# Four-layer cross-attention kernel under a manual schedule: the queue that issues the SBUF-to-SBUF copy of the grouped layer's queries

A Trainium2 kernel in Tile, reviewed for correctness before it was run.

## The reference

~~~python
import numpy as np
import jax
import jax.numpy as jnp
def _softmax(x, axis=-1):
    return jax.nn.softmax(x, axis=axis)
def _gelu(x):
    return jax.nn.gelu(x, approximate=True)
def _silu(x):
    return jax.nn.silu(x)
def _sigmoid(x):
    return jax.nn.sigmoid(x)
def _layernorm(x, axis=-1, eps=1e-05):
    m = jnp.mean(x, axis=axis, keepdims=True)
    v = jnp.var(x, axis=axis, keepdims=True)
    return (x - m) / jnp.sqrt(v + eps)
def _scatter_add(tgt, idx, src, axis=0):
    return tgt.at[idx].add(src)
def _segment_sum(src, seg, n):
    return jax.ops.segment_sum(src, seg, n)
kernel_name = 'mk_xattn_seq_d4_seqx_r4_cd2310'
def setup_inputs(seed: int=0):
    np.random.seed(seed)
    _w = jnp.asarray
    def _rec_inputs():
        import jax
        import jax.numpy as jnp
        _rk = jax.random.key(seed)
        x = -0.000125 + 0.9999 * jax.random.normal(jax.random.fold_in(_rk, 1), (4, 512, 256), jnp.float32)
        _lenS = 512 - jax.random.randint(jax.random.fold_in(_rk, 7), (4,), 0, max(1, 512 // 4) + 1, jnp.int32)
        _lenS2 = 1024 - jax.random.randint(jax.random.fold_in(_rk, 8), (4,), 0, max(1, 1024 // 4) + 1, jnp.int32)
        _ctx_2048P = jax.random.normal(jax.random.fold_in(_rk, 11), (4, 16, 512), jnp.float32)
        _ctx_2048c = jax.random.dirichlet(jax.random.fold_in(_rk, 511), 0.3 * jnp.ones((16,), jnp.float32), (4, 1024))
        _ctx_2048t = jnp.einsum('bsk,bkd->bsd', _ctx_2048c, _ctx_2048P)
        _ctx_2048t = _ctx_2048t * jax.lax.rsqrt(jnp.mean(jnp.square(_ctx_2048t)) + 1e-12) * 0.953939
        ctx_2048 = 5.36139e-06 + 1.00015 * (_ctx_2048t + 0.3 * jax.random.normal(jax.random.fold_in(_rk, 611), (4, 1024, 512), jnp.float32))
        _validS = jnp.arange(512)[None, :] < _lenS[:, None]
        _validS2 = jnp.arange(1024)[None, :] < _lenS2[:, None]
        _causal = jnp.tril(jnp.ones((512, 512), dtype=bool))
        mask_S_fk1 = jnp.where(_validS[0], 1.0, 0.0).astype(jnp.float32)
        mask_S_fk0 = jnp.where(_validS[0], 0.0, 1.0).astype(jnp.float32)
        return (x, ctx_2048, mask_S_fk1, mask_S_fk0)
    x, ctx_2048, mask_S_fk1, mask_S_fk0 = _rec_inputs()
    def _L0_xattn_setup():
        import jax, jax.numpy as jnp
        import numpy as np
        HEADS = 16
        HEAD_DIM = 64
        SUPPRESS = 20.0
        key = jax.random.key(seed)
        ks = jax.random.split(key, 8)
        B, HW, C, T, CT = (8, 1024, 256, 77, 512)
        inner = HEADS * HEAD_DIM
        scale = 0.02
        return {'hidden_states': jax.random.normal(ks[0], (B, HW, C), jnp.float32), 'encoder_hidden_states': jax.random.normal(ks[1], (B, T, CT), jnp.float32), 'mask_A': (jax.random.uniform(ks[2], (HW,)) > 0.5).astype(jnp.float32), 'mask_B': (jax.random.uniform(ks[3], (HW,)) > 0.5).astype(jnp.float32), 'Wq': jax.random.normal(ks[4], (C, inner), jnp.float32) * scale, 'Wk': jax.random.normal(ks[5], (CT, inner), jnp.float32) * scale, 'Wv': jax.random.normal(ks[6], (CT, inner), jnp.float32) * scale, 'Wo': jax.random.normal(ks[7], (inner, C), jnp.float32) * scale, 'bo': jnp.zeros((C,), jnp.float32), 'token_indices_A': jnp.array([2, 3], dtype=jnp.int64), 'token_indices_B': jnp.array([5, 6], dtype=jnp.int64)}
    _L0_xattn_all = _L0_xattn_setup()
    _L0_xattn_in = {k: v for k, v in _L0_xattn_all.items() if k in ('Wq', 'Wk', 'Wv', 'Wo', 'bo', 'token_indices_A', 'token_indices_B')}
    del _L0_xattn_all
    def _L1_xattn_setup():
        import jax, jax.numpy as jnp
        import numpy as np
        D_MODEL = 256
        N_HEADS = 16
        N_KV_HEADS = 4
        HEAD_DIM = D_MODEL // N_HEADS
        SPEAKER_DIM = 512
        EPS = 1e-05
        def rmsnorm(x, w, eps=EPS):
            xf = x.astype(jnp.float32)
            inv = jax.lax.rsqrt(jnp.mean(xf * xf, axis=-1, keepdims=True) + eps)
            return (xf * inv).astype(x.dtype) * w
        key = jax.random.key(seed)
        ks = jax.random.split(key, 7)
        B, T, S = (4, 512, 128)
        x = jax.random.normal(ks[0], (B, T, D_MODEL), dtype=jnp.float32)
        cond = jax.random.normal(ks[1], (B, S, SPEAKER_DIM), dtype=jnp.float32)
        sq = 0.02
        wq = jax.random.normal(ks[2], (D_MODEL, N_HEADS * HEAD_DIM), dtype=jnp.float32) * sq
        wk = jax.random.normal(ks[3], (SPEAKER_DIM, N_KV_HEADS * HEAD_DIM), dtype=jnp.float32) * sq
        wv = jax.random.normal(ks[4], (SPEAKER_DIM, N_KV_HEADS * HEAD_DIM), dtype=jnp.float32) * sq
        wo = jax.random.normal(ks[5], (N_HEADS * HEAD_DIM, D_MODEL), dtype=jnp.float32) * sq
        norm_w = jnp.ones((D_MODEL,), dtype=jnp.float32)
        return {'x': x, 'cond': cond, 'wq': wq, 'wk': wk, 'wv': wv, 'wo': wo, 'norm_w': norm_w}
    _L1_xattn_all = _L1_xattn_setup()
    _L1_xattn_in = {k: v for k, v in _L1_xattn_all.items() if k in ('wq', 'wk', 'wv', 'wo', 'norm_w')}
    del _L1_xattn_all
    def _L2_xattn_setup():
        import jax, jax.numpy as jnp
        import numpy as np
        HEADS = 16
        HEAD_DIM = 64
        SUPPRESS = 20.0
        key = jax.random.key(seed)
        ks = jax.random.split(key, 8)
        B, HW, C, T, CT = (8, 1024, 256, 77, 512)
        inner = HEADS * HEAD_DIM
        scale = 0.02
        return {'hidden_states': jax.random.normal(ks[0], (B, HW, C), jnp.float32), 'encoder_hidden_states': jax.random.normal(ks[1], (B, T, CT), jnp.float32), 'mask_A': (jax.random.uniform(ks[2], (HW,)) > 0.5).astype(jnp.float32), 'mask_B': (jax.random.uniform(ks[3], (HW,)) > 0.5).astype(jnp.float32), 'Wq': jax.random.normal(ks[4], (C, inner), jnp.float32) * scale, 'Wk': jax.random.normal(ks[5], (CT, inner), jnp.float32) * scale, 'Wv': jax.random.normal(ks[6], (CT, inner), jnp.float32) * scale, 'Wo': jax.random.normal(ks[7], (inner, C), jnp.float32) * scale, 'bo': jnp.zeros((C,), jnp.float32), 'token_indices_A': jnp.array([2, 3], dtype=jnp.int64), 'token_indices_B': jnp.array([5, 6], dtype=jnp.int64)}
    _L2_xattn_all = _L2_xattn_setup()
    _L2_xattn_in = {k: v for k, v in _L2_xattn_all.items() if k in ('Wq', 'Wk', 'Wv', 'Wo', 'bo', 'token_indices_A', 'token_indices_B')}
    del _L2_xattn_all
    def _L3_xattn_setup():
        import jax, jax.numpy as jnp
        import numpy as np
        HEADS = 16
        HEAD_DIM = 64
        SUPPRESS = 20.0
        key = jax.random.key(seed)
        ks = jax.random.split(key, 8)
        B, HW, C, T, CT = (8, 1024, 256, 77, 512)
        inner = HEADS * HEAD_DIM
        scale = 0.02
        return {'hidden_states': jax.random.normal(ks[0], (B, HW, C), jnp.float32), 'encoder_hidden_states': jax.random.normal(ks[1], (B, T, CT), jnp.float32), 'mask_A': (jax.random.uniform(ks[2], (HW,)) > 0.5).astype(jnp.float32), 'mask_B': (jax.random.uniform(ks[3], (HW,)) > 0.5).astype(jnp.float32), 'Wq': jax.random.normal(ks[4], (C, inner), jnp.float32) * scale, 'Wk': jax.random.normal(ks[5], (CT, inner), jnp.float32) * scale, 'Wv': jax.random.normal(ks[6], (CT, inner), jnp.float32) * scale, 'Wo': jax.random.normal(ks[7], (inner, C), jnp.float32) * scale, 'bo': jnp.zeros((C,), jnp.float32), 'token_indices_A': jnp.array([2, 3], dtype=jnp.int64), 'token_indices_B': jnp.array([5, 6], dtype=jnp.int64)}
    _L3_xattn_all = _L3_xattn_setup()
    _L3_xattn_in = {k: v for k, v in _L3_xattn_all.items() if k in ('Wq', 'Wk', 'Wv', 'Wo', 'bo', 'token_indices_A', 'token_indices_B')}
    del _L3_xattn_all
    return {'x': x, 'ctx_2048': ctx_2048, 'mask_S_fk1': mask_S_fk1, 'mask_S_fk0': mask_S_fk0, 'L0_xattn_Wq': _L0_xattn_in['Wq'], 'L0_xattn_Wk': _L0_xattn_in['Wk'], 'L0_xattn_Wv': _L0_xattn_in['Wv'], 'L0_xattn_Wo': _L0_xattn_in['Wo'], 'L0_xattn_bo': _L0_xattn_in['bo'], 'L0_xattn_token_indices_A': _L0_xattn_in['token_indices_A'], 'L0_xattn_token_indices_B': _L0_xattn_in['token_indices_B'], 'L1_xattn_wq': _L1_xattn_in['wq'], 'L1_xattn_wk': _L1_xattn_in['wk'], 'L1_xattn_wv': _L1_xattn_in['wv'], 'L1_xattn_wo': _L1_xattn_in['wo'], 'L1_xattn_norm_w': _L1_xattn_in['norm_w'], 'L2_xattn_Wq': _L2_xattn_in['Wq'], 'L2_xattn_Wk': _L2_xattn_in['Wk'], 'L2_xattn_Wv': _L2_xattn_in['Wv'], 'L2_xattn_Wo': _L2_xattn_in['Wo'], 'L2_xattn_bo': _L2_xattn_in['bo'], 'L2_xattn_token_indices_A': _L2_xattn_in['token_indices_A'], 'L2_xattn_token_indices_B': _L2_xattn_in['token_indices_B'], 'L3_xattn_Wq': _L3_xattn_in['Wq'], 'L3_xattn_Wk': _L3_xattn_in['Wk'], 'L3_xattn_Wv': _L3_xattn_in['Wv'], 'L3_xattn_Wo': _L3_xattn_in['Wo'], 'L3_xattn_bo': _L3_xattn_in['bo'], 'L3_xattn_token_indices_A': _L3_xattn_in['token_indices_A'], 'L3_xattn_token_indices_B': _L3_xattn_in['token_indices_B']}
def reference(x, ctx_2048, mask_S_fk1, mask_S_fk0, L0_xattn_Wq, L0_xattn_Wk, L0_xattn_Wv, L0_xattn_Wo, L0_xattn_bo, L0_xattn_token_indices_A, L0_xattn_token_indices_B, L1_xattn_wq, L1_xattn_wk, L1_xattn_wv, L1_xattn_wo, L1_xattn_norm_w, L2_xattn_Wq, L2_xattn_Wk, L2_xattn_Wv, L2_xattn_Wo, L2_xattn_bo, L2_xattn_token_indices_A, L2_xattn_token_indices_B, L3_xattn_Wq, L3_xattn_Wk, L3_xattn_Wv, L3_xattn_Wo, L3_xattn_bo, L3_xattn_token_indices_A, L3_xattn_token_indices_B):
    import jax
    import jax.numpy as jnp
    def _L0_xattn_ref(hidden_states, encoder_hidden_states, mask_A, mask_B, Wq, Wk, Wv, Wo, bo, token_indices_A, token_indices_B):
        import jax, jax.numpy as jnp
        import numpy as np
        HEADS = 16
        HEAD_DIM = 64
        SUPPRESS = 20.0
        B, HW, C = hidden_states.shape
        T = encoder_hidden_states.shape[1]
        residual = hidden_states
        q = hidden_states @ Wq
        k = encoder_hidden_states @ Wk
        v = encoder_hidden_states @ Wv
        q = q.reshape(B, HW, HEADS, HEAD_DIM).transpose(0, 2, 1, 3)
        k = k.reshape(B, T, HEADS, HEAD_DIM).transpose(0, 2, 1, 3)
        v = v.reshape(B, T, HEADS, HEAD_DIM).transpose(0, 2, 1, 3)
        scale = HEAD_DIM ** (-0.5)
        logits = jnp.einsum('bhqd,bhkd->bhqk', q, k) * scale
        suppress_A_in = 1.0 - mask_A
        suppress_B_in = 1.0 - mask_B
        col_bias = jnp.zeros((HW, T), logits.dtype)
        col_bias = col_bias.at[:, token_indices_A].set((-SUPPRESS * suppress_A_in)[:, None])
        col_bias = col_bias.at[:, token_indices_B].set((-SUPPRESS * suppress_B_in)[:, None])
        logits = logits + col_bias[None, None, :, :]
        probs = jax.nn.softmax(logits, axis=-1)
        out = jnp.einsum('bhqk,bhkd->bhqd', probs, v)
        out = out.transpose(0, 2, 1, 3).reshape(B, HW, HEADS * HEAD_DIM)
        out = out @ Wo + bo
        out = out + residual
        return out
    def _L1_xattn_ref(x, cond, wq, wk, wv, wo, norm_w):
        import jax, jax.numpy as jnp
        import numpy as np
        D_MODEL = 256
        N_HEADS = 16
        N_KV_HEADS = 4
        HEAD_DIM = D_MODEL // N_HEADS
        SPEAKER_DIM = 512
        EPS = 1e-05
        def rmsnorm(x, w, eps=EPS):
            xf = x.astype(jnp.float32)
            inv = jax.lax.rsqrt(jnp.mean(xf * xf, axis=-1, keepdims=True) + eps)
            return (xf * inv).astype(x.dtype) * w
        B, T, _ = x.shape
        S = cond.shape[1]
        n_rep = N_HEADS // N_KV_HEADS
        residual = x
        xn = rmsnorm(x, norm_w)
        q = (xn @ wq).reshape(B, T, N_HEADS, HEAD_DIM)
        k = (cond @ wk).reshape(B, S, N_KV_HEADS, HEAD_DIM)
        v = (cond @ wv).reshape(B, S, N_KV_HEADS, HEAD_DIM)
        qg = q.reshape(B, T, N_KV_HEADS, n_rep, HEAD_DIM)
        scale = 1.0 / np.sqrt(HEAD_DIM).astype(np.float32)
        scores = jnp.einsum('btgrd,bsgd->bgrts', qg, k) * scale
        attn = jax.nn.softmax(scores.astype(jnp.float32), axis=-1).astype(q.dtype)
        out = jnp.einsum('bgrts,bsgd->btgrd', attn, v).reshape(B, T, N_HEADS * HEAD_DIM)
        return residual + out @ wo
    def _L2_xattn_ref(hidden_states, encoder_hidden_states, mask_A, mask_B, Wq, Wk, Wv, Wo, bo, token_indices_A, token_indices_B):
        import jax, jax.numpy as jnp
        import numpy as np
        HEADS = 16
        HEAD_DIM = 64
        SUPPRESS = 20.0
        B, HW, C = hidden_states.shape
        T = encoder_hidden_states.shape[1]
        residual = hidden_states
        q = hidden_states @ Wq
        k = encoder_hidden_states @ Wk
        v = encoder_hidden_states @ Wv
        q = q.reshape(B, HW, HEADS, HEAD_DIM).transpose(0, 2, 1, 3)
        k = k.reshape(B, T, HEADS, HEAD_DIM).transpose(0, 2, 1, 3)
        v = v.reshape(B, T, HEADS, HEAD_DIM).transpose(0, 2, 1, 3)
        scale = HEAD_DIM ** (-0.5)
        logits = jnp.einsum('bhqd,bhkd->bhqk', q, k) * scale
        suppress_A_in = 1.0 - mask_A
        suppress_B_in = 1.0 - mask_B
        col_bias = jnp.zeros((HW, T), logits.dtype)
        col_bias = col_bias.at[:, token_indices_A].set((-SUPPRESS * suppress_A_in)[:, None])
        col_bias = col_bias.at[:, token_indices_B].set((-SUPPRESS * suppress_B_in)[:, None])
        logits = logits + col_bias[None, None, :, :]
        probs = jax.nn.softmax(logits, axis=-1)
        out = jnp.einsum('bhqk,bhkd->bhqd', probs, v)
        out = out.transpose(0, 2, 1, 3).reshape(B, HW, HEADS * HEAD_DIM)
        out = out @ Wo + bo
        out = out + residual
        return out
    def _L3_xattn_ref(hidden_states, encoder_hidden_states, mask_A, mask_B, Wq, Wk, Wv, Wo, bo, token_indices_A, token_indices_B):
        import jax, jax.numpy as jnp
        import numpy as np
        HEADS = 16
        HEAD_DIM = 64
        SUPPRESS = 20.0
        B, HW, C = hidden_states.shape
        T = encoder_hidden_states.shape[1]
        residual = hidden_states
        q = hidden_states @ Wq
        k = encoder_hidden_states @ Wk
        v = encoder_hidden_states @ Wv
        q = q.reshape(B, HW, HEADS, HEAD_DIM).transpose(0, 2, 1, 3)
        k = k.reshape(B, T, HEADS, HEAD_DIM).transpose(0, 2, 1, 3)
        v = v.reshape(B, T, HEADS, HEAD_DIM).transpose(0, 2, 1, 3)
        scale = HEAD_DIM ** (-0.5)
        logits = jnp.einsum('bhqd,bhkd->bhqk', q, k) * scale
        suppress_A_in = 1.0 - mask_A
        suppress_B_in = 1.0 - mask_B
        col_bias = jnp.zeros((HW, T), logits.dtype)
        col_bias = col_bias.at[:, token_indices_A].set((-SUPPRESS * suppress_A_in)[:, None])
        col_bias = col_bias.at[:, token_indices_B].set((-SUPPRESS * suppress_B_in)[:, None])
        logits = logits + col_bias[None, None, :, :]
        probs = jax.nn.softmax(logits, axis=-1)
        out = jnp.einsum('bhqk,bhkd->bhqd', probs, v)
        out = out.transpose(0, 2, 1, 3).reshape(B, HW, HEADS * HEAD_DIM)
        out = out @ Wo + bo
        out = out + residual
        return out
    x = _L0_xattn_ref(x, ctx_2048, mask_S_fk1, mask_S_fk0, L0_xattn_Wq, L0_xattn_Wk, L0_xattn_Wv, L0_xattn_Wo, L0_xattn_bo, L0_xattn_token_indices_A, L0_xattn_token_indices_B)
    x = _L1_xattn_ref(x, ctx_2048, L1_xattn_wq, L1_xattn_wk, L1_xattn_wv, L1_xattn_wo, L1_xattn_norm_w)
    x = _L2_xattn_ref(x, ctx_2048, mask_S_fk1, mask_S_fk0, L2_xattn_Wq, L2_xattn_Wk, L2_xattn_Wv, L2_xattn_Wo, L2_xattn_bo, L2_xattn_token_indices_A, L2_xattn_token_indices_B)
    x = _L3_xattn_ref(x, ctx_2048, mask_S_fk1, mask_S_fk0, L3_xattn_Wq, L3_xattn_Wk, L3_xattn_Wv, L3_xattn_Wo, L3_xattn_bo, L3_xattn_token_indices_A, L3_xattn_token_indices_B)
    return x
_drawn_inputs = setup_inputs
def setup_inputs(seed=0):
    import zlib
    import numpy as np
    out = dict(_drawn_inputs(seed))
    spreads = {'L0_xattn_bo': (0.0, 0.1),
     'L1_xattn_norm_w': (1.0, 0.6),
     'L2_xattn_bo': (0.0, 0.1),
     'L3_xattn_bo': (0.0, 0.1)}
    factors = {'mask_S_fk1': 8.0,
     'mask_S_fk0': 8.0,
     'L0_xattn_Wq': 8.0,
     'L0_xattn_Wk': 8.0,
     'L1_xattn_wq': 8.0,
     'L1_xattn_wk': 8.0,
     'L2_xattn_Wq': 8.0,
     'L2_xattn_Wk': 8.0,
     'L3_xattn_Wq': 8.0,
     'L3_xattn_Wk': 8.0}
    for name, (base, spread) in spreads.items():
        noise = np.random.default_rng([zlib.crc32(name.encode()), seed]).standard_normal(out[name].shape)
        drawn = base * np.exp(spread * noise) if base else spread * noise
        out[name] = jnp.asarray(drawn.astype(out[name].dtype))
    for name, factor in factors.items():
        out[name] = (out[name] * factor).astype(out[name].dtype)
    return out
~~~

## The kernel before

This version deadlocked:

~~~text
DeadlockException: Deadlock detected!
Tile wv_0_1_4_2031 (needed by I-2032, InstDMACopy from kernel.py::290) is waiting for a slot of tag 'wv' of pool 'sb' (bufs=2); all of that tag's slots are held by wv_0_1_3_1831, wv_1_0_0_1835.
If the tiles on a line above must be live at the same time, raise bufs= for their tag or give some of them another tag.
  line 827, in kernel: with _tile.TileContext(nc) as tc:
~~~

~~~python
from contextlib import ExitStack
import concourse.bass as bass
import concourse.tile as tile
from concourse import mybir
from concourse.masks import make_identity
from concourse._compat import with_exitstack
FP = mybir.dt.float32
BF = mybir.dt.bfloat16
I32 = mybir.dt.int32
AF = mybir.ActivationFunctionType
ALU = mybir.AluOpType
AX = mybir.AxisListType
PSUM = bass.MemoryType.PSUM
P = 128
B, S, C = 4, 512, 256
T, CT = 1024, 512
NI = S // P
NT = T // P
KC = C // P
KT = CT // P
EPS = 1e-5
SUPPRESS = 20.0
class Group:
    def __init__(self, **kw):
        self.__dict__.update(kw)
        self.masked = self.l != 1
        self.rows = [slice(64 * j, 64 * (j + 1)) for j in range(2)]
        self.name = f"{self.l}_{self.b}_{self.u}"
def units(b):
    out = []
    for l in range(4):
        for u in range(8):
            out.append(
                Group(l=l, b=b, u=u, p=u, r=u // 2, h=u % 2, first=u == 0, last=u == 7)
            )
    return out
MASKED_TURNS = (
    "00000000111....1111100000000..0011111111000000000000"
    "00111111111111111100000000..001111111100000011111111"
)
GROUPED_TURNS = (
    "...........00000000....11111111....................."
    ".....00000000........11111111......................."
)
def order():
    streams = [units(0) + units(2), units(1) + units(3)]
    steps = []
    for turns in zip(MASKED_TURNS, GROUPED_TURNS):
        steps.append([None if s == "." else streams[int(s)].pop(0) for s in turns])
        assert all(g is None or g.masked == (n == 0) for n, g in enumerate(steps[-1]))
    assert not any(streams)
    return steps
@with_exitstack
def kernel_body(ctx: ExitStack, tc: tile.TileContext, a: dict, out: bass.AP):
    nc = tc.nc
    def pool(name, **kw):
        return ctx.enter_context(tc.tile_pool(name=name, bufs=1, **kw))
    sb = pool("sb")
    ps = pool("ps", space=PSUM)
    def t_(shape, tag, name, bufs=1, dtype=FP):
        return sb.tile(shape, dtype, tag=tag, name=name, bufs=bufs)
    ps_all = ps.tile([P, 4, 1024], FP, tag="ps", name="ps")
    places = [0, 1, 2, 3]
    class Place:
        def __init__(self):
            self.n = places.pop(0)
            self.ap = ps_all[:, self.n, :]
        def back(self):
            places.append(self.n)
    st_all = t_([P, 2, NT + 1, 2 * S], "st", "st")
    def st_slot(n):
        return st_all[:, n // (NT + 1), n % (NT + 1), :]
    ctx.enter_context(tc.manual_schedule())
    ident = t_([P, P], "ident", "ident")
    make_identity(nc, ident)
    ones = t_([P, P], "ones", "ones")
    nc.vector.memset(ones, 1.0)
    eps = t_([P, 1], "eps", "eps")
    nc.vector.memset(eps, EPS)
    sel = t_([P, 4, 32], "sel", "sel")
    nc.vector.tensor_copy(
        sel, ident.rearrange("p (g d) -> p g d", d=32)[:, :, 16:17].to_broadcast([P, 4, 32])
    )
    row16 = t_([P, 2], "row16", "row16")
    nc.vector.reduce_sum(
        row16[:, 0:1], ident.rearrange("p (g d) -> p g d", d=32)[:, :, 16], axis=AX.X
    )
    nc.vector.tensor_scalar(row16[:, 1:2], row16[:, 0:1], -1.0, None, ALU.mult)
    def one_row(j):
        t = ident[:, j : j + 1]
        return t
    part = t_([P, 5], "part", "part")
    for n in range(3):
        nc.vector.tensor_tensor(part[:, n : n + 1], one_row(n), one_row(3 + n), ALU.add)
        nc.vector.tensor_tensor(part[:, n : n + 1], part[:, n : n + 1], one_row(64 + n), ALU.add)
        nc.vector.tensor_tensor(part[:, n : n + 1], part[:, n : n + 1], one_row(67 + n), ALU.add)
    for n in range(2):
        nc.vector.reduce_sum(part[:, 3 + n : 4 + n], ident[:, 3 * n : 3 * n + 3], axis=AX.X)
        rest = t_([P, 1], "rest", f"rest{n}")
        nc.vector.reduce_sum(rest, ident[:, 64 + 3 * n : 64 + 3 * n + 3], axis=AX.X)
        nc.vector.tensor_tensor(part[:, 3 + n : 4 + n], part[:, 3 + n : 4 + n], rest, ALU.add)
    aug_q = t_([P, S], "aug_q", "aug_q", dtype=BF)
    aug_k = {}
    MASKED = (0, 2, 3)
    NX = 4 * len(MASKED)
    FAR = 4.0 * T
    rank = t_([P, NX], "rank", "rank")
    key_rows = {}
    def order_keys():
        tok_i = t_([P, NX], "tok_i", "tok_i", dtype=I32)
        for i, l in enumerate(MASKED):
            for j, n in enumerate("AB"):
                at = 4 * i + 2 * j
                (nc.sync, nc.scalar, nc.gpsimd)[i].dma_start(
                    out=tok_i[:, at : at + 2],
                    in_=a[f"L{l}_xattn_token_indices_{n}"].partition_broadcast(P),
                )
        def room(n, k=NX):
            return st_slot(17)[:, n * 256 : n * 256 + k]
        def square(n):
            return room(n, NX * NX).rearrange("p (j i) -> p j i", i=NX)
        def of_j(t):
            return t.rearrange("p (j o) -> p j o", o=1).to_broadcast([P, NX, NX])
        def of_i(t):
            return t.rearrange("p (o i) -> p o i", o=1).to_broadcast([P, NX, NX])
        tok, valid, first, far = (t_([P, NX], n, n) for n in ("tok", "valid", "first", "far"))
        pos, key = t_([P, NT], "pos", "pos"), t_([P, NT], "key", "key")
        col, some = t_([P, 1], "col", "col"), t_([P, 4], "some", "some")
        before = square(0)
        nc.gpsimd.iota(
            before, pattern=[[1, NX], [-1, NX]], base=0, channel_multiplier=0,
            allow_small_or_imprecise_dtypes=True,
        )
        nc.gpsimd.iota(
            pos, pattern=[[P, NT]], base=0, channel_multiplier=1, allow_small_or_imprecise_dtypes=True
        )
        nc.vector.tensor_copy(tok, tok_i)
        nc.vector.tensor_scalar(far, tok, 0.0, float(T), ALU.is_lt, ALU.mult)
        nc.vector.tensor_tensor(tok, tok, far, ALU.add)
        nc.vector.tensor_scalar(valid, tok, 0.0, None, ALU.is_ge)
        nc.vector.scalar_tensor_tensor(valid, tok, float(T), valid, ALU.is_lt, ALU.mult)
        same = square(1)
        nc.vector.tensor_tensor(same, of_j(tok), of_i(tok), ALU.is_equal)
        nc.vector.scalar_tensor_tensor(same, before, 0.5, same, ALU.is_gt, ALU.mult)
        nc.vector.tensor_reduce(first, same, AX.X, ALU.max)
        nc.vector.scalar_tensor_tensor(first, first, 0.5, valid, ALU.is_lt, ALU.mult)
        nc.vector.tensor_tensor(same, of_j(tok), of_i(tok), ALU.is_gt)
        nc.vector.tensor_tensor(same, same, of_i(first), ALU.mult)
        nc.vector.reduce_sum(rank, same, axis=AX.X)
        nc.vector.reduce_sum(some[:, 0:1], first, axis=AX.X)
        nc.vector.tensor_tensor(far, tok, rank, ALU.subtract)
        nc.vector.scalar_tensor_tensor(far, far, -FAR, first, ALU.add, ALU.mult)
        nc.vector.tensor_scalar(far, far, FAR, None, ALU.add)
        nc.vector.tensor_copy(col, pos[:, 0:1])
        nc.vector.tensor_scalar(pos, pos, some[:, 0:1], None, ALU.subtract)
        beyond = room(2, NT * NX).rearrange("p (t j) -> p t j", j=NX)
        nc.vector.tensor_tensor(
            beyond, pos.rearrange("p (t o) -> p t o", o=1).to_broadcast([P, NT, NX]),
            far.rearrange("p (o j) -> p o j", o=1).to_broadcast([P, NT, NX]), ALU.is_ge,
        )
        nc.vector.reduce_sum(key, beyond, axis=AX.X)
        nc.vector.tensor_tensor(key, key, pos, ALU.add)
        nc.vector.tensor_scalar(far, rank, col, None, ALU.is_equal)
        nc.vector.tensor_tensor(far, far, first, ALU.mult)
        nc.vector.tensor_tensor(far, far, tok, ALU.mult)
        nc.vector.reduce_sum(some[:, 1:2], far, axis=AX.X)
        nc.vector.tensor_scalar(some[:, 2:3], pos[:, 0:1], 0.0, None, ALU.is_ge)
        nc.vector.scalar_tensor_tensor(
            key[:, 0:1], key[:, 0:1], some[:, 2:3], some[:, 1:2], ALU.mult, ALU.add
        )
        for b in range(B):
            key_rows[b] = t_([P, NT], f"key_rows{b}", f"key_rows{b}", dtype=I32)
            nc.vector.tensor_scalar(key_rows[b], key, float(T * b), None, ALU.add)
        nc.vector.scalar_tensor_tensor(rank, rank, 1.0, valid, ALU.add, ALU.mult)
        nc.vector.tensor_scalar(rank, rank, 1.0, None, ALU.subtract)
    def load_masks():
        def st_tile(name, shape, _n=[8]):
            _n[0] += 1
            return st_slot(_n[0])[:, 0 : shape[1]]
        m = st_tile("mask", (P, S))
        nc.vector.memset(m, 0.0)
        for j in range(2):
            for n, name in enumerate(("mask_S_fk1", "mask_S_fk0")):
                nc.sync.dma_start(
                    out=m[64 * j + 3 * n : 64 * j + 3 * n + 3, :], in_=a[name].partition_broadcast(3)
                )
        nc.vector.tensor_scalar(m, m, 1.0, SUPPRESS, ALU.subtract, ALU.mult)
        total = st_tile("mask_total", (P, S))
        nc.vector.memset(total, 0.0)
        for n in range(3):
            low = st_tile(f"mask_bf{n}", (P, S)).bitcast(BF)[:, 0:S]
            nc.vector.tensor_copy(low, m)
            wide = st_tile(f"mask_wide{n}", (P, S))
            nc.vector.tensor_copy(wide, low)
            nc.vector.scalar_tensor_tensor(
                total, wide, part[:, n : n + 1], total, ALU.mult, ALU.add
            )
            if n < 2:
                nc.vector.tensor_tensor(m, m, wide, ALU.subtract)
        nc.vector.tensor_copy(aug_q, total)
    def make_keys():
        key = st_slot(15)[:, 0:P]
        nc.gpsimd.iota(
            key, pattern=[[1, P]], base=0, channel_multiplier=0, allow_small_or_imprecise_dtypes=True
        )
        for i, l in enumerate(MASKED):
            at = []
            for j in range(2):
                t = st_slot(15 + i // 2)[:, (1 + 2 * (i % 2) + j) * P : (2 + 2 * (i % 2) + j) * P]
                one, two = (rank[:, 4 * i + 2 * j + n : 4 * i + 2 * j + n + 1] for n in range(2))
                nc.vector.tensor_scalar(t, key, one, None, ALU.is_equal)
                nc.vector.scalar_tensor_tensor(t, key, two, t, ALU.is_equal, ALU.max)
                at.append(t)
            nc.vector.scalar_tensor_tensor(at[0], at[1], 0.5, at[0], ALU.is_lt, ALU.mult)
            nc.vector.tensor_scalar(at[0], at[0], part[:, 3:4], None, ALU.mult)
            aug_k[l] = t_([P, P], f"aug_k{l}", f"aug_k{l}", dtype=BF)
            nc.vector.scalar_tensor_tensor(
                aug_k[l], at[1], part[:, 4:5], at[0], ALU.mult, ALU.add
            )
    columns = {}
    def load_column(name):
        t = t_([P, KC], "col" + name, "col" + name)
        nc.sync.dma_start(out=t, in_=a[name].rearrange("(k p) -> p k", p=P))
        columns[name] = t
    xs, ctx_t = {}, {}
    def new_state(l, b):
        xs[l, b] = t_([P, KC, S], "x", f"x_{l}_{b}", bufs=5)
        return xs[l, b]
    def load_parts(b, first):
        at_slot = [-1]
        def raw_tile(name, shape):
            if not first:
                return t_(list(shape), "stage", name)
            at_slot[0] += 1
            return st_slot(at_slot[0]).rearrange("p (i c) -> p i c", i=shape[1])
        def part_x():
            raw = raw_tile(f"xraw{b}", (P, NI, C))
            nc.sync.dma_start(out=raw, in_=a["x"][b].rearrange("(i p) c -> p i c", p=P))
            def rest():
                x = new_state(0, b)
                w = Place()
                m = w.ap
                for kc in range(KC):
                    for i in range(NI):
                        nc.tensor.transpose(
                            m[:, kc * S + i * P : kc * S + (i + 1) * P],
                            raw[:, i, kc * P : (kc + 1) * P], ident,
                        )
                return lambda: (nc.scalar.copy(x, m.rearrange("p (k q) -> p k q", q=S)), w.back())
            return rest
        def part_ctx(n):
            if n == 0:
                ctx_t[b] = t_([P, KT, T], "ctx", f"ctx{b}", bufs=3)
            raw = raw_tile(f"craw_{b}_{n}", (P, 2, CT))
            for i in range(2):
                nc.gpsimd.indirect_dma_start(
                    out=raw[:, i, :], out_offset=None,
                    in_=a["ctx_2048"].rearrange("b t c -> (b t) c"),
                    in_offset=bass.IndirectOffsetOnAxis(
                        ap=key_rows[b][:, 2 * n + i : 2 * n + i + 1], axis=0
                    ),
                )
            def rest():
                w = Place()
                m = w.ap
                for k in range(KT):
                    for i in range(2):
                        nc.tensor.transpose(
                            m[:, (2 * k + i) * P : (2 * k + i + 1) * P],
                            raw[:, i, k * P : (k + 1) * P], ident,
                        )
                def evacuate():
                    nc.scalar.copy(
                        ctx_t[b][:, :, 2 * n * P : 2 * (n + 1) * P],
                        m.rearrange("p (k q) -> p k q", q=2 * P),
                    )
                    w.back()
                return evacuate
            return rest
        context = [lambda n=n: part_ctx(n) for n in range(4)]
        return [part_x] + context if first else context + [part_x]
    def w_tile(g, n, kk, bufs):
        return t_([P, kk, P], f"w{n}", f"w{n}_{g.name}", bufs=bufs)
    def load_k(g):
        if g.masked or g.first:
            g.wk = load_kv(g, "k")
    def load_kv(g, n):
        w = w_tile(g, n, KT, 2)
        if g.masked:
            nc.sync.dma_start(
                out=w,
                in_=a[f"L{g.l}_xattn_W{n}"][:, g.p * P : (g.p + 1) * P].rearrange("(k p) c -> p k c", p=P),
            )
        else:
            nc.gpsimd.memset(w, 0.0)
            for k in range(KT):
                nc.sync.dma_start(
                    out=w[:, k, :].rearrange("p (g d) -> p g d", d=32)[:, :, 0:16],
                    in_=a[f"L1_xattn_w{n}"][k * P : (k + 1) * P, :].rearrange("p (g d) -> p g d", d=16),
                )
        return w
    def load_qvo(g):
        if g.masked or g.first:
            g.wv = load_kv(g, "v")
        if g.masked:
            cols = slice(g.p * P, (g.p + 1) * P)
            g.wq = w_tile(g, "q", KC, 2)
            nc.sync.dma_start(
                out=g.wq, in_=a[f"L{g.l}_xattn_Wq"][:, cols].rearrange("(k p) c -> p k c", p=P)
            )
        elif g.h == 0:
            g.wq = w_tile(g, "q1", KC, 1)
            nc.gpsimd.memset(g.wq, 0.0)
            for k in range(KC):
                nc.sync.dma_start(
                    out=g.wq[:, k, :].rearrange("p (g d) -> p g d", d=32)[:, :, 0:16],
                    in_=a["L1_xattn_wq"][k * P : (k + 1) * P, :].rearrange(
                        "p (g r d) -> p g r d", r=4, d=16
                    )[:, :, g.r, :],
                )
    def load_o(g):
        if g.masked or g.h == 1:
            g.wo = t_([P, C], "wo", f"wo_{g.name}", bufs=4)
        if g.masked:
            nc.sync.dma_start(out=g.wo, in_=a[f"L{g.l}_xattn_Wo"][g.p * P : (g.p + 1) * P, :])
        elif g.h == 1:
            nc.gpsimd.memset(g.wo, 0.0)
            for i in range(4):
                at = 64 * i + 16 * g.r
                nc.sync.dma_start(out=g.wo[32 * i : 32 * i + 16, :], in_=a["L1_xattn_wo"][at : at + 16, :])
    gq = {}
    def k_half(g, n):
        if not g.masked:
            return k_grouped(g, n)
        if n == 0:
            g.kt = t_([P, T], "kt", f"kt_{g.name}", bufs=2)
        w = Place()
        m = w.ap[:, 0:512]
        for k in range(KT):
            nc.tensor.matmul(
                m, lhsT=g.wk[:, k, :], rhs=ctx_t[g.b][:, k, n * 512 : (n + 1) * 512],
                start=(k == 0), stop=(k == KT - 1),
            )
        return lambda: (nc.scalar.copy(g.kt[:, n * 512 : (n + 1) * 512], m), w.back())
    def k_grouped(g, h):
        if h == 0:
            g.kts = [t_([P, T // 2], f"kt1{i}", f"kt1{i}_{g.name}") for i in range(2)]
            g.kt = g.kts[0]
        w = Place()
        m = w.ap[:, 0:512]
        for k in range(KT):
            for odd in range(2):
                nc.tensor.matmul(
                    m[64 * odd : 64 * (odd + 1), :], lhsT=g.wk[:, k, 64 * h : 64 * (h + 1)],
                    rhs=ctx_t[g.b][:, k, :].rearrange("p (i e q) -> p e i q", e=2, q=P)[:, odd],
                    start=(k == 0), stop=(k == KT - 1),
                )
        return lambda: (
            nc.scalar.activation(g.kts[h], m, AF.Identity, bias=row16[:, 0:1]), w.back()
        )
    def v_half(g, n):
        v_begin(g, n)
        return v_end(g, n)
    def v_begin(g, n):
        if n == 0:
            g.v = t_([P, NT, P], "v" if g.masked else "v1", f"v_{g.name}", bufs=2 if g.masked else 1)
        g.v_place = Place()
        v_quarter(g, n, 0)
    def v_quarter(g, n, half):
        m = g.v_place.ap[:, 0:512]
        for t in range(2 * half, 2 * half + 2):
            for k in range(KT):
                nc.tensor.matmul(
                    m[:, t * P : (t + 1) * P],
                    lhsT=ctx_t[g.b][:, k, (4 * n + t) * P : (4 * n + t + 1) * P], rhs=g.wv[:, k, :],
                    start=(k == 0), stop=(k == KT - 1),
                )
    def v_end(g, n):
        v_quarter(g, n, 1)
        w = g.v_place
        m = w.ap[:, 0:512]
        def evacuate():
            nc.scalar.copy(g.v[:, 4 * n : 4 * n + 4, :], m.rearrange("p (t q) -> p t q", q=P))
            w.back()
            if not g.masked:
                v = g.v.rearrange("p t (g d) -> p t g d", d=32)
                nc.vector.memset(v[:, 4 * n : 4 * n + 4, :, 16:17], 1.0)
        return evacuate
    def project_q(g):
        if g.masked:
            g.qt = t_([P, S], "qt", f"qt_{g.name}", bufs=2)
        else:
            g.qts = [t_([P, S], f"qt1{i}", f"qt1{i}_{g.name}") for i in range(2)]
            g.qt = g.qts[0]
        x = xs[g.l, g.b] if g.masked else gq[g.b, "xn"]
        w = Place()
        m = w.ap[:, 0:S]
        for k in range(KC):
            nc.tensor.matmul(m, lhsT=g.wq[:, k, :], rhs=x[:, k, :], start=(k == 0), stop=(k == KC - 1))
        def evacuate():
            if g.masked:
                nc.scalar.mul(g.qt, m, 0.125)
            else:
                for h in range(2):
                    here, there = (slice(64 * i, 64 * (i + 1)) for i in (h, 1 - h))
                    nc.scalar.mul(g.qts[h][here, :], m[here, :], 0.25)
                    nc.sync.dma_start(out=g.qts[h][there, :], in_=g.qts[h][here, :])
            w.back()
        return evacuate
    def reciprocal_rows(out_, in_, room):
        turned = room[:, 0:S]
        short = t_([P, S // 32, 1], "short", f"short{len(turns)}")
        turns.append(0)
        nc.vector.transpose(turned, in_)
        nc.vector.reciprocal(short, turned.rearrange("p (c r) -> p c r", r=32)[:, :, 0:1])
        nc.vector.transpose(
            out_.rearrange("p (c r) -> p c r", r=32), short.to_broadcast([P, S // 32, 32])
        )
    turns = []
    def norm_square(b):
        gq[b, "xn"] = t_([P, KC, S], "xn", f"xn{b}")
        nc.scalar.activation(gq[b, "xn"], xs[1, b], AF.Square)
    def rms_norm(b, room):
        x, xn, nw = xs[1, b], gq[b, "xn"], columns["L1_xattn_norm_w"]
        w = Place()
        m = w.ap[:, 0:S]
        for k in range(KC):
            nc.tensor.matmul(m, lhsT=ones, rhs=xn[:, k, :], start=(k == 0), stop=(k == KC - 1))
        def evacuate():
            inv = t_([P, S], "stage", f"inv{b}")
            nc.scalar.activation(inv, m, AF.Sqrt, bias=eps, scale=1.0 / C)
            w.back()
            reciprocal_rows(inv, inv, room)
            for k in range(KC):
                nc.vector.scalar_tensor_tensor(
                    xn[:, k, :], x[:, k, :], nw[:, k : k + 1], inv, ALU.mult, ALU.mult
                )
        return evacuate
    def maxima_pair(g, i):
        for odd, w in enumerate(logits_pair(g, i)):
            if i == 0 and odd == 0:
                nc.scalar.copy(g.mx, w.ap)
            else:
                nc.vector.tensor_tensor(g.mx, g.mx, w.ap, ALU.max)
            w.back()
    def logits_pair(g, i):
        ws = [Place(), Place()]
        for odd in range(2):
            for j in range(2):
                rows = slice(64 * odd + 32 * j, 64 * odd + 32 * (j + 1))
                nc.tensor.matmul(
                    ws[odd].ap[:, j * S : (j + 1) * S], lhsT=g.kt[rows, i * P : (i + 1) * P],
                    rhs=g.qt[rows, :], start=True, stop=True,
                )
        return ws
    def lower_queries(g):
        w = Place()
        m = w.ap[:, 0:S]
        for n in range(NI):
            for c in range(4):
                column = NI * (c % 2) + n
                nc.tensor.matmul(
                    m[32 * c : 32 * (c + 1), n * P : (n + 1) * P],
                    lhsT=g.mcol[:, column : column + 1].to_broadcast([P, 32]), rhs=ident,
                    start=True, stop=True,
                )
        nc.vector.scalar_tensor_tensor(g.qt, m, row16[:, 1:2], g.qt, ALU.mult, ALU.add)
        w.back()
    def exponentials_pair(g, i):
        for odd, w in enumerate(logits_pair(g, i)):
            nc.scalar.activation(g.st[2 * i + odd], w.ap, AF.Exp)
            w.back()
    def scores(g, within):
        g.st = [st_slot((NT + 1) * g.ring + t) for t in range(NT)]
        g.mx = st_slot((NT + 1) * g.ring + NT)
        for t in range(NT):
            w = Place()
            m = w.ap
            keys = slice(t * P, (t + 1) * P)
            for j in range(2):
                nc.tensor.matmul(
                    m[:, j * S : (j + 1) * S], lhsT=g.kt[g.rows[j], keys], rhs=g.qt[g.rows[j], :],
                    start=True, stop=t > 0,
                )
            if t == 0:
                for j in range(2):
                    nc.tensor.matmul(
                        m[:, j * S : (j + 1) * S], lhsT=aug_k[g.l][g.rows[j], keys],
                        rhs=aug_q[g.rows[j], :], start=False, stop=True,
                    )
            nc.scalar.copy(g.st[t], m)
            w.back()
            if t:
                nc.vector.tensor_tensor(g.mx, g.st[0] if t == 1 else g.mx, g.st[t], ALU.max)
            if t == 5:
                within()
    def place_out(g):
        g.place = Place()
        g.po, g.psum = g.place.ap[:, 0:S], g.place.ap[:, S : 2 * S]
    def attend(g, blocks=range(NT)):
        for t in blocks:
            for j in range(2):
                rows = g.rows[j]
                if not g.masked:
                    rows = slice(64 * g.h + 32 * j, 64 * g.h + 32 * (j + 1))
                at, first, last = rows, 0, NT - 1
                if not g.masked:
                    at = slice(64 * (t % 2) + 32 * j, 64 * (t % 2) + 32 * (j + 1))
                    first, last = t % 2, NT - 2 + t % 2
                nc.tensor.matmul(
                    g.po[at, :], lhsT=g.v[:, t, rows], rhs=g.st[t][:, j * S : (j + 1) * S],
                    start=(t == first), stop=(t == last),
                )
    def keep_even(g):
        if g.h == 0:
            gq[g.b, "o"] = t_([P, S], "o1", f"o1_{g.name}")
        nc.scalar.copy(gq[g.b, "o"][64 * g.h : 64 * (g.h + 1), :], g.po[0:64, :])
    def keep_odd(g):
        half = gq[g.b, "o"][64 * g.h : 64 * (g.h + 1), :]
        nc.vector.tensor_tensor(half, half, g.po[64:128, :], ALU.add)
        if g.h == 0:
            g.place.back()
    def sums(g):
        if g.masked:
            for j in range(2):
                nc.tensor.matmul(
                    g.psum[g.rows[j], :], lhsT=ones[:, 0:64], rhs=g.acc[:, j * S : (j + 1) * S],
                    start=True, stop=True,
                )
        else:
            nc.tensor.matmul(
                g.psum, lhsT=sel.rearrange("p g d -> p (g d)"), rhs=gq[g.b, "o"], start=True, stop=True
            )
    def max_rows(g):
        g.mcol = t_([P, 2 * NI], "mcol", f"mcol_{g.name}", bufs=3)
        quarter = t_([P, 32], "quarter", f"quarter_{g.name}")
        half = t_([64, 32], "half", f"half_{g.name}")
        nc.vector.tensor_reduce(
            quarter, g.mx.rearrange("p (b x) -> p b x", x=32), AX.X, ALU.max, apply_transpose=True
        )
        nc.vector.tensor_tensor(half, quarter[0:64, :], quarter[64:128, :], ALU.max)
        of = half.rearrange("x (c h) -> x h c", h=4)
        for h in range(4):
            nc.vector.tensor_tensor(
                g.mcol[32 * h : 32 * (h + 1), :], of[0:32, h, :], of[32:64, h, :], ALU.max
            )
    def max_everywhere(g):
        g.mb_place = Place()
        g.mb = g.mb_place.ap
        for n in range(2 * NI):
            nc.tensor.transpose(
                g.mb[:, n * P : (n + 1) * P], g.mcol[:, n : n + 1].to_broadcast([P, P]), ident
            )
    def exponentials(g, t):
        st = g.st[t]
        nc.vector.tensor_tensor(st, st, g.mb, ALU.subtract)
        if t == NT - 1:
            g.mb_place.back()
        nc.scalar.activation(st, st, AF.Exp)
        if t == 0:
            return
        g.acc = g.mx
        if t < g.now:
            running_sum(g, t)
    def attend_last(g):
        place_out(g)
        parts_of = [g.st[t] for t in range(g.now, NT)] + [g.acc]
        def add(n):
            for j in range(2):
                nc.tensor.matmul(
                    g.psum[g.rows[j], :], lhsT=ones[:, 0:64], rhs=parts_of[n][:, j * S : (j + 1) * S],
                    start=(n == 0), stop=(n == NT - g.now),
                )
        for t in range(NT):
            for j in range(2):
                nc.tensor.matmul(
                    g.po[g.rows[j], :], lhsT=g.v[:, t, g.rows[j]], rhs=g.st[t][:, j * S : (j + 1) * S],
                    start=(t == 0), stop=(t == NT - 1),
                )
            if t >= g.now:
                add(t - g.now)
        add(NT - g.now)
    def running_sum(g, t):
        nc.gpsimd.tensor_tensor(g.acc, g.st[0] if t == 1 else g.acc, g.st[t], ALU.add)
    def normalise(g):
        g.ot = t_([P, S], "ot", f"ot_{g.name}", bufs=2)
        reciprocal_rows(g.ot, g.psum, g.mx)
        nc.vector.tensor_tensor(g.ot, g.po if g.masked else gq[g.b, "o"], g.ot, ALU.mult)
        g.place.back()
    def project_out(g):
        x, acc = xs[g.l, g.b], xs.get((g.l + 1, g.b))
        opens = acc is None
        if opens:
            acc = new_state(g.l + 1, g.b)
        w = Place()
        m = w.ap
        for k in range(KC):
            nc.tensor.matmul(
                m[:, k * S : (k + 1) * S], lhsT=g.wo[:, k * P : (k + 1) * P], rhs=g.ot,
                start=True, stop=True,
            )
        y = m.rearrange("p (k q) -> p k q", q=S)
        if opens and g.masked:
            bo = columns[f"L{g.l}_xattn_bo"]
            for k in range(KC):
                nc.vector.scalar_tensor_tensor(
                    acc[:, k, :], y[:, k, :], bo[:, k : k + 1], x[:, k, :], ALU.add, ALU.add
                )
        else:
            nc.vector.tensor_tensor(acc, y, x if opens else acc, ALU.add)
        w.back()
    def store(b):
        x = xs[4, b]
        o = t_([P, NI, C], "stage", f"out{b}")
        w = Place()
        m = w.ap
        for i in range(NI):
            for k in range(KC):
                nc.tensor.transpose(
                    m[:, i * C + k * P : i * C + (k + 1) * P], x[:, k, i * P : (i + 1) * P], ident
                )
        nc.scalar.copy(o, m.rearrange("p (i c) -> p i c", c=C))
        w.back()
        nc.sync.dma_start(out=out[b].rearrange("(i p) c -> p i c", p=P), in_=o)
    steps = order()
    masked = [g for g, _ in steps if g]
    step_of = {(g.l, g.b, g.u): n for n, both in enumerate(steps) for g in both if g}
    for n, g in enumerate(masked):
        g.n, g.ring = n, n % 2
    def at(n):
        return steps[n] if 0 <= n < len(steps) else (None, None)
    def masked_at(n):
        return masked[n] if n < len(masked) else None
    def head(g):
        return steps[step_of[1, g.b, 0]][1]
    def share(g):
        g.kt = head(g).kts[g.h]
        if g.h == 1:
            g.qt = steps[step_of[1, g.b, g.u - 1]][1].qts[1]
    parts = {}
    for b in range(B):
        first = next(g for g in masked if (g.b, g.l, g.u) == (b, 0, 0))
        for n, part_of in enumerate(load_parts(b, first.n == 0)):
            at_step = -1
            if first.n:
                before = masked[first.n - 2]
                at_step = step_of[before.l, before.b, before.u] - 5 + n
            parts.setdefault(at_step, []).append(part_of)
    def run(items):
        for _, w in items:
            done = w()
            if callable(done):
                done()
    order_keys()
    rests = [p() for p in parts[-1]]
    g0, g1 = masked[0:2]
    load_k(g0)
    load_qvo(g0)
    load_k(g1)
    load_masks()
    make_keys()
    rests[1:1] = [lambda: project_q(g0)]
    rests[4:4] = [lambda: k_half(g0, 0)]
    for w in rests + [lambda: k_half(g0, 1)]:
        w()()
    load_k(masked[2])
    load_qvo(g1)
    for l in (0, 2, 3):
        load_column(f"L{l}_xattn_bo")
    load_column("L1_xattn_norm_w")
    attended = None
    count = 0
    ready = []
    left = {b: 32 - 4 for b in range(B)}
    for n in range(len(steps) + 2):
        g, lam = at(n)
        follows, coming = at(n + 1)
        soon = at(n + 2)[1]
        g1, attended = attended, g
        ring = count % 2
        count += 1 if g else 0
        rests = [p() for p in parts.get(n, ())] if n >= 0 else []
        def load_weights():
            if g and masked_at(g.n + 3):
                load_k(masked_at(g.n + 3))
            if at(n + 3)[1] and at(n + 3)[1].first:
                load_k(at(n + 3)[1])
            if g and masked_at(g.n + 2):
                load_qvo(masked_at(g.n + 2))
            if soon:
                load_qvo(soon)
            for each in (g, lam):
                if each:
                    load_o(each)
        if n > 0:
            load_weights()
        fill = []
        if follows:
            fill.append((1.7, lambda: project_q(follows)))
        if coming and coming.h == 0:
            fill.append((1.7, lambda: project_q(coming)))
        late = []
        if lam:
            def attend_grouped():
                lam.v = head(lam).v
                place_out(lam)
                attend(lam)
                return lambda: keep_even(lam)
            fill.append((3.6, attend_grouped))
            late.append(lambda: keep_odd(lam))
        if n == 0:
            fill += [(3.4, lambda h=h: k_half(g1_, h)) for g1_ in masked[1:2] for h in range(2)]
        if g and masked_at(g.n + 2):
            fill += [(3.4, lambda h=h: k_half(masked[g.n + 2], h)) for h in range(2)]
        if soon and soon.first:
            fill += [(3.4, lambda h=h: k_half(soon, h)) for h in range(2)]
        fill += [(1.0, rest) for rest in rests]
        def values(of):
            return [
                (1.8, lambda h=h, part=part: part(of, h)) for h in range(2) for part in (v_begin, v_end)
            ]
        if g and masked_at(g.n + 1):
            fill += values(masked[g.n + 1])
        if coming and coming.first:
            fill += values(coming)
        if g:
            g.now = NT if masked_at(g.n + 1) else 4
            scores(g, lambda: lower_queries(lam) if lam else None)
        elif lam:
            lower_queries(lam)
        outs, ready = ready, []
        if lam:
            lam.st = [st_slot((NT + 1) * ((count - 1 + (0 if g else 1) + 1) % 2) + t) for t in range(NT)]
            if g1:
                place_out(g1)
                sums(g1)
                attend(g1, range(0, 2))
            for i in range(NT // 2):
                if g1 and i < 3:
                    attend(g1, range(2 + 2 * i, 4 + 2 * i))
                exponentials_pair(lam, i)
        elif g1 and g:
            place_out(g1)
            attend(g1)
            sums(g1)
        elif g1:
            attend_last(g1)
        if n == 0:
            run(values(g))
        if g:
            max_rows(g)
        if lam and g1:
            normalise(g1)
            ready.append(g1)
        for each in outs:
            project_out(each)
            left[each.b] -= 1
        events = []
        if g:
            max_everywhere(g)
            events = [(0.4 + 1.13 * t, lambda t=t: exponentials(g, t)) for t in range(NT)]
        def pass_events(us):
            while events and events[0][0] < us:
                events.pop(0)[1]()
        def behind_exponentials():
            pass_events(99.0)
            while late:
                late.pop(0)()
        if g1 and not lam:
            late.append(lambda: normalise(g1))
        pairs = []
        if coming:
            coming.mx = st_slot((NT + 1) * (count % 2) + NT)
            start = 9.5 if g else 3.5
            pairs = [(start + us, i) for i, us in enumerate((0.0, 1.0, 5.5, 8.5))]
        now = 0.0
        def pair(i):
            if i == 0:
                behind_exponentials()
                share(coming)
            maxima_pair(coming, i)
        for us, w in fill:
            while pairs and pairs[0][0] <= now:
                pair(pairs.pop(0)[1])
                now += 1.0
            done = w()
            now += us
            if callable(done):
                pass_events(now)
                done()
        while pairs:
            pair(pairs.pop(0)[1])
        behind_exponentials()
        if lam and lam.h == 1:
            sums(lam)
        if coming:
            max_rows(coming)
        if lam and lam.h == 1:
            normalise(lam)
            ready.append(lam)
        if g1 and g1 not in ready:
            ready.append(g1)
        if soon and soon.first:
            norm_square(soon.b)
            rms_norm(soon.b, st_slot((NT + 1) * (count % 2) + NT))()
        if n == 0:
            load_weights()
        for b in range(B):
            if left[b] == 0:
                left[b] = -1
                store(b)
def kernel(**inputs):
    import numpy as _np
    import concourse.bacc as _bacc
    import concourse.tile as _tile
    from concourse import mybir as _mybir
    from concourse.bass_utils import run_bass_kernel_spmd as _run
    nc = _bacc.Bacc("TRN2", target_bir_lowering=False, num_devices=1)
    arrays, args = {}, {}
    for name, value in inputs.items():
        v = _np.ascontiguousarray(value)
        arrays[f"in_{name}_dram"] = v
        args[name] = nc.dram_tensor(
            f"in_{name}_dram", v.shape, _mybir.dt.from_np(v.dtype), kind="ExternalInput"
        ).ap()
    out = nc.dram_tensor("out_0_dram", (B, S, C), _mybir.dt.float32, kind="ExternalOutput").ap()
    with _tile.TileContext(nc) as tc:
        kernel_body(tc, args, out)
    r = _run(nc, [arrays], core_ids=[0])
    return r.results[0]["out_0_dram"]
~~~

## The change

The kernel runs three masked cross-attention layers and one grouped-query layer over four batch items, interleaving two streams of units under a hand-written per-engine order. In the grouped layer each projected query half is scaled by ScalarE into its own 64 partitions and copied by DMA to the other 64, so that even and odd key blocks can use different row tiles of the PE array. The change issues that copy from the ScalarE queue, right behind the multiply that produces its source. The sync queue is left to weight, mask, column, L0 token-index and `x` loads and to output stores.

~~~diff
--- before.py
+++ after.py
@@ -403,9 +403,9 @@
             else:
                 for h in range(2):
                     here, there = (slice(64 * i, 64 * (i + 1)) for i in (h, 1 - h))
                     nc.scalar.mul(g.qts[h][here, :], m[here, :], 0.25)
-                    nc.sync.dma_start(out=g.qts[h][there, :], in_=g.qts[h][here, :])
+                    nc.scalar.dma_start(out=g.qts[h][there, :], in_=g.qts[h][here, :])
             w.back()
         return evacuate
     def reciprocal_rows(out_, in_, room):
         turned = room[:, 0:S]
~~~

## The check

The check is the build for the chip, then a run in the instruction-level simulator with its race detector on. The run must end, and the outputs must be finite and agree with the reference within bounds. The ways it can end:

A. it passes
B. a data race: two accesses to the same memory (SBUF, PSUM or DRAM) that nothing orders, a PSUM bank conflict among them
C. a semaphore race: a wait that different increments can meet, or an increment or clear that is not ordered with a wait and can change what the wait sees
D. deadlock or hang: instructions wait on each other for ever, whether the build finds the cycle, the simulator stops, or the run times out
E. NaN or inf turns up in an output or on the way
F. wrong values: finite, but they differ from the reference by more than the check allows
G. a read of memory that was never written or still holds another tile's data, or an access out of bounds
H. the build refuses the kernel: no space, an operand or instruction that the hardware rules do not allow, or a check of the builder such as low-precision accumulation
I. the chip stops the program with an error

## The review, before the run

**The old cycle.** Under `manual_schedule` every queue keeps program order. Region dependences therefore point backwards, and only a slot wait can point forwards.

At step 10 (`g`=0_1_2, `coming`=1_0_0), `load_weights` puts `wv_0_1_4` on sync. Both `wv` slots belong to tiles read in that same step's fill: `values(masked[11])` and `values(coming)`. The fill clock runs 1.7, 5.1, 8.5, 10.3, so `pair(0)` (due at 9.5) falls after the first `v_begin`. Its `logits_pair` needs the copied half of `qts`. That copy sat on sync behind the blocked load, while PE stood before the rest of `values`. That closes the cycle.

**After the change.** For its source, the copy waits only on the `nc.scalar.mul` before it on the same queue. The slot of `qt10`/`qt11` was already awaited by that multiply. Its earlier readers (`exponentials_pair` and `lower_queries` of the h=1 unit) precede the fill. No new slot wait enters ScalarE. PE passes the pair, finishes `values(0_1_3)`, and `wv_0_1_4` gets its slot. Behind it on sync are only `wq_0_1_4` and `wo_0_1_2`, neither needed in step 10.

**The other grouped starts (first units at 23, 57, 73).**
- Steps 20, 54, 70: grouped `wk` waits for `k_half(masked[g.n+2])` of the same step, whose weights came a step earlier. The GpSimd memset delays `running_sum`, which PE needs only in the next step's `sums`.
- Steps 21, 55, 71: masked `wk` waits for `k_half`, and grouped `wv` waits for `values`. No pairs run there.
- Steps 22, 56, 72: same shape as step 10. `pair(0)` comes at 10.2, before `values`, and now needs no copy from sync.
- Steps 55–59 also load `craw`/`xraw`. The indirect DMAs of step 55 precede the blocked memset on GpSimd, so `rests` can run.

**Least trusted: `ot`, bufs=2.** At step 17, `outs` holds 0_1_3 and 1_0_5, both unread. `normalise(g1)` allocates a third `ot` before `project_out`, so VectorE waits on a later PE read. PE must reach that read without VectorE. `places` is FIFO: three places are free and `g.place.back()` appends `g1`'s place last, so neither `project_out` pops it. Their matmuls need only old `ot`, loaded `wo` and places drained earlier. The slot frees; no cycle. Steps 25 and 59 are alike.

**Other tags, peak live against bufs.**
- `wo`: g(n), g(n-1), g(n-2) and one grouped tile = 4 of 4.
- `x`: 5 of 5 at step 59 (x_3_1, x_4_1, x_1_2, x_2_2, x_0_3).
- `ctx` 3, `kt` 2, `v` 2, `wq` 2, `mcol` 3: all fit.
- `wq1`, `xn`, `o1`, `v1`, `kt1*`: the previous tile's last read lies in the past.
- `stage`: `craw` is drained in the fill, before `inv` at the end of the step.

**Ordering and races.** The copy reads the `here` rows after the multiply and writes the disjoint `there` rows. Tile tracks both, and the later `lower_queries` write to `qt`. A DMA that follows its producer on the same queue still gets a semaphore wait from Tile.

**PSUM.** Even and odd halves of `k_grouped` and `attend` accumulate in different quadrants. The Trainium skill's PSUM page clears bits per bank and quadrant, so their starts do not disturb each other. The row tiles of `logits_pair` write separate banks.

**Layout and numerics.** `qts[h]` gets groups 2h and 2h+1 in both halves, matching `kts[h]`. Row 16 of each 32 is 1 in the keys and minus the maximum in the queries. `v` column 16 is 1.0 for the sum. The copy is fp32 to fp32, and HWDGE takes it because nothing is cast. No value or shape changes.

**Uninitialised reads.** Padded weights are memset first, and both halves of each `qts` are written before `logits_pair`.

**SBUF.** About 205 KiB of the roughly 208 usable, unchanged.

The residual risk is a fault in steps 11–105, which the earlier deadlock may have hidden.

Chances: A 0.80, B 0.03, C 0.01, D 0.09, E 0.01, F 0.03, G 0.01, H 0.01, I 0.01.
Forecast: A.

## The result

The version gave wrong values.

~~~text
output 0 (4, 512, 256): relative error 1.047e-01 (under 2e-2 is asked for); farthest at (1, 463, 81): -0.774430513381958 for 0.10409080982208252
~~~

## The repair

A later version passed the same check. Against the failing version:

~~~diff
--- before.py
+++ after.py
@@ -582,9 +582,9 @@
         add(NT - g.now)
     def running_sum(g, t):
         nc.gpsimd.tensor_tensor(g.acc, g.st[0] if t == 1 else g.acc, g.st[t], ALU.add)
-    def normalise(g):
+    def normalise(g, room):
         g.ot = t_([P, S], "ot", f"ot_{g.name}", bufs=2)
-        reciprocal_rows(g.ot, g.psum, g.mx)
+        reciprocal_rows(g.ot, g.psum, room)
         nc.vector.tensor_tensor(g.ot, g.po if g.masked else gq[g.b, "o"], g.ot, ALU.mult)
         g.place.back()
     def project_out(g):
@@ -750,7 +750,7 @@
         if g:
             max_rows(g)
         if lam and g1:
-            normalise(g1)
+            normalise(g1, g1.mx)
             ready.append(g1)
         for each in outs:
             project_out(each)
@@ -767,7 +767,7 @@
             while late:
                 late.pop(0)()
         if g1 and not lam:
-            late.append(lambda: normalise(g1))
+            late.append(lambda: normalise(g1, g1.mx))
         pairs = []
         if coming:
             coming.mx = st_slot((NT + 1) * (count % 2) + NT)
@@ -796,7 +796,7 @@
         if coming:
             max_rows(coming)
         if lam and lam.h == 1:
-            normalise(lam)
+            normalise(lam, st_slot((NT + 1) * (count % 2) + NT))
             ready.append(lam)
         if g1 and g1 not in ready:
             ready.append(g1)
~~~

## Why

**The fault.** One scratch slot serves two owners in the same step. `normalise(lam)` calls `reciprocal_rows(g.ot, g.psum, g.mx)`, which first writes `turned = room[:, 0:S]` into `lam.mx`. By then that slot holds the softmax sum of the masked unit running beside `lam`.

**Which slot.** A grouped unit gets its slot one step early: `coming.mx = st_slot((NT + 1) * (count % 2) + NT)`. There `count` is the number of masked units so far, which equals `g.n` of the next step's masked unit if there is one. That unit takes `g.ring = n % 2` and `g.mx = st_slot((NT + 1) * g.ring + NT)`. The two slots are the same.

Counted out for step 16, where `lam` is 1_0_5 and `g` is 0_1_4 with n = 12:

1. At step 15 `count` is 12, so `lam.mx` is slot 8. `max_rows(coming)` reads it, and it is then free.
2. At step 16 `scores(g, ...)` writes maxima into slot 8. `exponentials` sets `g.acc = g.mx`, and `running_sum` accumulates there on GpSimd.
3. `pass_events(now)` issues the last of these sums during the fill, before the first pair.
4. `normalise(lam)` overwrites the first 512 columns of slot 8.
5. At step 17 `sums(g1)` reads `g.acc`. The first of the two heads gets a wrong denominator.

**The size.** `lam.psum` has equal rows within each group of 32. The Trainium skill's VectorE page says DVE transposes 32×32 blocks independently. The ones-matmul over the overwritten columns therefore adds 4 groups × 32 queries = 128 grouped-layer sums. With the maximum subtracted each is about 1 or more, so the denominator is about 128 or more where the true sum lies between about 1 and 1024. The result is finite and wrong. Every access is ordered, so no race is reported.

**How often.** The call runs when `lam.h == 1`, 16 times. At steps 12, 14, 28 and 78 no masked unit runs beside it and nothing is lost. The other twelve steps (16, 18, 24, 26, 30, 58, 60, 62, 64, 74, 76, 80) damage 0_1_4, 0_1_6, 2_0_4, 2_0_6, 3_0_0, 3_1_4, 3_1_6, 0_3_0, 0_3_2, 2_2_4, 2_2_6 and 3_2_0. Batch 1 is hit in layer 0 and again in layer 3, which fits the farthest element at (1, 463, 81).

**The repair.** `normalise(lam, st_slot((NT + 1) * (count % 2) + NT))` is the cure. With a masked unit beside `lam`, `count` has already been raised, so this is the other ring's slot. Its earlier contents are spent: `sums(g1)`, where the step has a `g1`, came earlier in the step, and `max_rows(coming)`, where it has a `coming`, comes just before. With no masked unit it is the same slot as before. `rms_norm` already borrows its room by that expression.

The `room` parameter only carries the choice. Both `normalise(g1, g1.mx)` lines keep their behaviour and are safe, since `sums(g1)` or `attend_last` has read the sum first.

**The change under review.** Moving the copy to `nc.scalar.dma_start` has no part in the wrong values. The version before it has the same slot lines, but its build stopped at the deadlock. With the copy moved, the program ran to its outputs.

**Not settled.** Only one error figure and one element are shown. How the error divides among the twelve units is not run.

## On a chip

It would do the same harm on a chip: the overwrite and the later read are properly ordered instructions, so the wrong denominators are what the program itself computes. This rests on the code; no chip run is shown.

## The review in hindsight

The review cleared the deadlock correctly, and the run bears that out. Beyond a short check of the grouped layer's layout, it then judged values by the diff: "No value or shape changes." That holds for the moved copy, but the version before had never run to an output, so nothing vouched for the rest of the arithmetic.

The gap is in "Other tags, peak live against bufs". That list counts tags of the pool. `st` is a single tile with `bufs=1`, cut by hand into 18 slots through `st_slot`, and the review never lists who owns each slot when. Tile orders accesses to those slots but cannot refuse a reuse that comes too early.

The review did look at `normalise`, but only for its `ot` slot and `place.back()`. It did not ask what `g.mx` means as scratch for a grouped unit. Setting `coming.mx` of step 15, with `count % 2`, beside `g.mx` of step 16, with `g.ring = n % 2`, gives slot 8 for both, and `g.acc = g.mx` shows that the slot is still live when `normalise(lam)` writes it.

The closing remark that the deadlock may have hidden a fault in steps 11–105 pointed at the right region. It was not followed up, and F was left at 0.03.

## What to carry to other kernels

When a change lets a deadlocked kernel run for the first time, review all of the arithmetic behind the deadlock, since no earlier run has vouched for it. Where one large tile is cut into slots by index, write down for every step who last wrote each slot and who still has to read it; ordered accesses raise no race when a slot is reused too early. Check scratch arguments in particular, because a buffer that is spent for its old owner may already hold a new owner's live sum.
